# Reordered edge-stage loops of the graph network kernel: first gather/transpose loop, first aggregation loop, and destination-row loads

A Trainium2 kernel in raw Bass, reviewed for correctness before it was run.

## The reference

~~~python
import numpy as np
import jax
import jax.numpy as jnp
def _softmax(x, axis=-1):
    return jax.nn.softmax(x, axis=axis)
def _gelu(x):
    return jax.nn.gelu(x, approximate=True)
def _silu(x):
    return jax.nn.silu(x)
def _sigmoid(x):
    return jax.nn.sigmoid(x)
def _layernorm(x, axis=-1, eps=1e-05):
    m = jnp.mean(x, axis=axis, keepdims=True)
    v = jnp.var(x, axis=axis, keepdims=True)
    return (x - m) / jnp.sqrt(v + eps)
def _scatter_add(tgt, idx, src, axis=0):
    return tgt.at[idx].add(src)
def _segment_sum(src, seg, n):
    return jax.ops.segment_sum(src, seg, n)
kernel_name = 'mk_gnn_resnorm_d4_gnn_r64_7b1b7d'
def setup_inputs(seed: int=0):
    np.random.seed(seed)
    _w = jnp.asarray
    def _rec_inputs():
        import jax
        import jax.numpy as jnp
        _gk = jax.random.key(seed)
        x = -0.000202 + 1 * jax.random.normal(jax.random.fold_in(_gk, 1), (50000, 128), jnp.float32)
        src = jax.random.randint(jax.random.fold_in(_gk, 2), (12500,), 0, 50000, jnp.int32)
        dst = jnp.minimum((50000 * jax.random.uniform(jax.random.fold_in(_gk, 3), (12500,)) ** 2.0).astype(jnp.int32), 49999)
        _o = jnp.argsort(dst, stable=True)
        src = src[_o]
        dst = dst[_o]
        edge_attr_128 = 2.93046e-05 + 1.00006 * jax.random.normal(jax.random.fold_in(_gk, 13), (12500, 128), jnp.float32)
        edge_weight = jax.random.uniform(jax.random.fold_in(_gk, 15), (12500,), jnp.float32, 0.0, 0.999998)
        return (x, src, dst, edge_attr_128, edge_weight)
    x, src, dst, edge_attr_128, edge_weight = _rec_inputs()
    def _L0_gnn_setup():
        import jax, jax.numpy as jnp
        import numpy as np
        N_NODES = 50000
        N_EDGES = 12500
        D = 128
        def _graphconv_both(x, src, dst, W, b, n_nodes):
            ones = jnp.ones_like(src, dtype=x.dtype)
            deg_out = jax.ops.segment_sum(ones, src, num_segments=n_nodes)
            deg_in = jax.ops.segment_sum(ones, dst, num_segments=n_nodes)
            norm_src = jax.lax.rsqrt(jnp.maximum(deg_out, 1.0))
            norm_dst = jax.lax.rsqrt(jnp.maximum(deg_in, 1.0))
            h = x * norm_src[:, None] @ W
            msgs = h[src]
            agg = jax.ops.segment_sum(msgs, dst, num_segments=n_nodes)
            return agg * norm_dst[:, None] + b
        key = jax.random.key(seed)
        k1, k2, k3, k4, k5, k6, k7, k8 = jax.random.split(key, 8)
        features = jax.random.normal(k1, (N_NODES, D), dtype=jnp.float32)
        src = jax.random.randint(k2, (N_EDGES,), 0, N_NODES)
        dst = jax.random.randint(k3, (N_EDGES,), 0, N_NODES)
        s = 1.0 / np.sqrt(D)
        W_conv = jax.random.uniform(k4, (D, D), jnp.float32, -s, s)
        b_conv = jnp.zeros((D,), jnp.float32)
        s2 = 1.0 / np.sqrt(2 * D)
        W_aggr = jax.random.uniform(k5, (2 * D, D), jnp.float32, -s2, s2)
        b_aggr = jax.random.uniform(k6, (D,), jnp.float32, -s2, s2)
        return {'features': features, 'src': src, 'dst': dst, 'W_conv': W_conv, 'b_conv': b_conv, 'W_aggr': W_aggr, 'b_aggr': b_aggr}
    _L0_gnn_all = _L0_gnn_setup()
    _L0_gnn_in = {k: v for k, v in _L0_gnn_all.items() if k in ('W_conv', 'b_conv', 'W_aggr', 'b_aggr')}
    del _L0_gnn_all
    def _L1_gnn_setup():
        import jax, jax.numpy as jnp
        import numpy as np
        N_NODES = 100000
        N_EDGES = 25000
        IN_FEATS = 128
        N_HIDDEN = 128
        key = jax.random.key(seed)
        k1, k2, k3, k4 = jax.random.split(key, 4)
        features = jax.random.normal(k1, (N_NODES, IN_FEATS), dtype=jnp.float32)
        src = jax.random.randint(k2, (N_EDGES,), 0, N_NODES, dtype=jnp.int32)
        dst = jax.random.randint(k3, (N_EDGES,), 0, N_NODES, dtype=jnp.int32)
        weight = jax.random.normal(k4, (IN_FEATS, N_HIDDEN), dtype=jnp.float32) * (1.0 / np.sqrt(IN_FEATS))
        bias = jnp.zeros((N_HIDDEN,), dtype=jnp.float32)
        return {'features': features, 'src': src, 'dst': dst, 'weight': weight, 'bias': bias}
    _L1_gnn_all = _L1_gnn_setup()
    _L1_gnn_in = {k: v for k, v in _L1_gnn_all.items() if k in ('weight', 'bias')}
    del _L1_gnn_all
    def _L2_gnn_setup():
        import jax, jax.numpy as jnp
        import numpy as np
        N_NODES = 50000
        N_EDGES = 10000
        C = 128
        BN_EPS = 0.0001
        def elu(x):
            return jnp.where(x > 0, x, jnp.expm1(x))
        def batchnorm_train(x, gamma, beta):
            mean = jnp.mean(x, axis=0)
            var = jnp.mean((x - mean) ** 2, axis=0)
            return gamma * (x - mean) * jax.lax.rsqrt(var + BN_EPS) + beta
        key = jax.random.key(seed)
        ks = jax.random.split(key, 8)
        x = jax.random.normal(ks[0], (N_NODES, C), dtype=jnp.float32)
        edge_index = jax.random.randint(ks[1], (2, N_EDGES), 0, N_NODES, dtype=jnp.int32)
        edge_attr = jax.random.normal(ks[2], (N_EDGES, C), dtype=jnp.float32)
        u = jax.random.normal(ks[3], (1, C), dtype=jnp.float32)
        batch = jnp.zeros((N_NODES,), dtype=jnp.int32)
        s1 = 1.0 / np.sqrt(2 * C)
        W1 = jax.random.uniform(ks[4], (2 * C, C), jnp.float32, -s1, s1)
        b1 = jnp.zeros((C,), jnp.float32)
        g1 = jnp.ones((C,), jnp.float32)
        be1 = jnp.zeros((C,), jnp.float32)
        W2 = jax.random.uniform(ks[5], (2 * C, C), jnp.float32, -s1, s1)
        b2 = jnp.zeros((C,), jnp.float32)
        g2 = jnp.ones((C,), jnp.float32)
        be2 = jnp.zeros((C,), jnp.float32)
        return dict(x=x, edge_index=edge_index, edge_attr=edge_attr, u=u, batch=batch, W1=W1, b1=b1, g1=g1, be1=be1, W2=W2, b2=b2, g2=g2, be2=be2)
    _L2_gnn_all = _L2_gnn_setup()
    _L2_gnn_in = {k: v for k, v in _L2_gnn_all.items() if k in ('u', 'W1', 'b1', 'g1', 'be1', 'W2', 'b2', 'g2', 'be2')}
    del _L2_gnn_all
    def _L3_gnn_setup():
        import jax, jax.numpy as jnp
        import numpy as np
        N_NODES = 100000
        N_EDGES = 10000
        DIM = 128
        key = jax.random.key(seed)
        k1, k2, k3, k4, k5 = jax.random.split(key, 5)
        x = jax.random.normal(k1, (N_NODES, DIM), dtype=jnp.float32)
        edge_index = jax.random.randint(k2, (2, N_EDGES), 0, N_NODES, dtype=jnp.int64)
        edge_weight = jax.random.uniform(k3, (N_EDGES,), dtype=jnp.float32)
        W = jax.random.normal(k4, (DIM, DIM), dtype=jnp.float32) * (1.0 / np.sqrt(DIM))
        b = jax.random.normal(k5, (DIM,), dtype=jnp.float32) * 0.01
        return {'x': x, 'edge_index': edge_index, 'edge_weight': edge_weight, 'W': W, 'b': b}
    _L3_gnn_all = _L3_gnn_setup()
    _L3_gnn_in = {k: v for k, v in _L3_gnn_all.items() if k in ('W', 'b')}
    del _L3_gnn_all
    return {'x': x, 'src': src, 'dst': dst, 'edge_attr_128': edge_attr_128, 'edge_weight': edge_weight, 'L0_gnn_W_conv': _L0_gnn_in['W_conv'], 'L0_gnn_b_conv': _L0_gnn_in['b_conv'], 'L0_gnn_W_aggr': _L0_gnn_in['W_aggr'], 'L0_gnn_b_aggr': _L0_gnn_in['b_aggr'], 'L1_gnn_weight': _L1_gnn_in['weight'], 'L1_gnn_bias': _L1_gnn_in['bias'], 'L2_gnn_u': _L2_gnn_in['u'], 'L2_gnn_W1': _L2_gnn_in['W1'], 'L2_gnn_b1': _L2_gnn_in['b1'], 'L2_gnn_g1': _L2_gnn_in['g1'], 'L2_gnn_be1': _L2_gnn_in['be1'], 'L2_gnn_W2': _L2_gnn_in['W2'], 'L2_gnn_b2': _L2_gnn_in['b2'], 'L2_gnn_g2': _L2_gnn_in['g2'], 'L2_gnn_be2': _L2_gnn_in['be2'], 'L3_gnn_W': _L3_gnn_in['W'], 'L3_gnn_b': _L3_gnn_in['b']}
def reference(x, src, dst, edge_attr_128, edge_weight, L0_gnn_W_conv, L0_gnn_b_conv, L0_gnn_W_aggr, L0_gnn_b_aggr, L1_gnn_weight, L1_gnn_bias, L2_gnn_u, L2_gnn_W1, L2_gnn_b1, L2_gnn_g1, L2_gnn_be1, L2_gnn_W2, L2_gnn_b2, L2_gnn_g2, L2_gnn_be2, L3_gnn_W, L3_gnn_b):
    import jax
    import jax.numpy as jnp
    def _L0_gnn_ref(features, src, dst, W_conv, b_conv, W_aggr, b_aggr):
        import jax, jax.numpy as jnp
        import numpy as np
        N_NODES = 50000
        N_EDGES = 12500
        D = 128
        def _graphconv_both(x, src, dst, W, b, n_nodes):
            ones = jnp.ones_like(src, dtype=x.dtype)
            deg_out = jax.ops.segment_sum(ones, src, num_segments=n_nodes)
            deg_in = jax.ops.segment_sum(ones, dst, num_segments=n_nodes)
            norm_src = jax.lax.rsqrt(jnp.maximum(deg_out, 1.0))
            norm_dst = jax.lax.rsqrt(jnp.maximum(deg_in, 1.0))
            h = x * norm_src[:, None] @ W
            msgs = h[src]
            agg = jax.ops.segment_sum(msgs, dst, num_segments=n_nodes)
            return agg * norm_dst[:, None] + b
        x = _graphconv_both(features, src, dst, W_conv, b_conv, N_NODES)
        x = jnp.concatenate([x, features], axis=1)
        return x @ W_aggr + b_aggr
    def _L1_gnn_ref(features, src, dst, weight, bias):
        import jax, jax.numpy as jnp
        import numpy as np
        N_NODES = 100000
        N_EDGES = 25000
        IN_FEATS = 128
        N_HIDDEN = 128
        n = features.shape[0]
        ones_e = jnp.ones(src.shape[0], dtype=features.dtype)
        deg_out = jnp.clip(jax.ops.segment_sum(ones_e, src, num_segments=n), 1.0)
        deg_in = jnp.clip(jax.ops.segment_sum(ones_e, dst, num_segments=n), 1.0)
        h = features * jax.lax.rsqrt(deg_out)[:, None]
        agg = jax.ops.segment_sum(h[src], dst, num_segments=n)
        agg = agg * jax.lax.rsqrt(deg_in)[:, None]
        out = agg @ weight + bias
        return jax.nn.relu(out)
    def _L2_gnn_ref(x, edge_index, edge_attr, u, batch, W1, b1, g1, be1, W2, b2, g2, be2):
        import jax, jax.numpy as jnp
        import numpy as np
        N_NODES = 50000
        N_EDGES = 10000
        C = 128
        BN_EPS = 0.0001
        def elu(x):
            return jnp.where(x > 0, x, jnp.expm1(x))
        def batchnorm_train(x, gamma, beta):
            mean = jnp.mean(x, axis=0)
            var = jnp.mean((x - mean) ** 2, axis=0)
            return gamma * (x - mean) * jax.lax.rsqrt(var + BN_EPS) + beta
        row, col = (edge_index[0], edge_index[1])
        h = jnp.concatenate([x[row], edge_attr], axis=1)
        h = elu(batchnorm_train(h @ W1 + b1, g1, be1))
        sums = jax.ops.segment_sum(h, col, num_segments=x.shape[0])
        cnt = jax.ops.segment_sum(jnp.ones((h.shape[0],), h.dtype), col, num_segments=x.shape[0])
        agg = sums / jnp.maximum(cnt, 1.0)[:, None]
        z = jnp.concatenate([x, agg], axis=1)
        return elu(batchnorm_train(z @ W2 + b2, g2, be2))
    def _L3_gnn_ref(x, edge_index, edge_weight, W, b):
        import jax, jax.numpy as jnp
        import numpy as np
        N_NODES = 100000
        N_EDGES = 10000
        DIM = 128
        row, col = (edge_index[0], edge_index[1])
        msgs = edge_weight[:, None] * x[row]
        agg = jax.ops.segment_sum(msgs, col, num_segments=x.shape[0])
        return agg @ W.T + b
    edge_index = jnp.stack([src, dst])
    batch0 = jnp.zeros((50000,), jnp.int32)
    x = _layernorm(x + _L0_gnn_ref(x, src, dst, L0_gnn_W_conv, L0_gnn_b_conv, L0_gnn_W_aggr, L0_gnn_b_aggr), axis=-1)
    x = _layernorm(x + _L1_gnn_ref(x, src, dst, L1_gnn_weight, L1_gnn_bias), axis=-1)
    x = _layernorm(x + _L2_gnn_ref(x, edge_index, edge_attr_128, L2_gnn_u, batch0, L2_gnn_W1, L2_gnn_b1, L2_gnn_g1, L2_gnn_be1, L2_gnn_W2, L2_gnn_b2, L2_gnn_g2, L2_gnn_be2), axis=-1)
    x = _layernorm(x + _L3_gnn_ref(x, edge_index, edge_weight, L3_gnn_W, L3_gnn_b), axis=-1)
    return x
_drawn_inputs = setup_inputs
def setup_inputs(seed=0):
    import zlib
    import numpy as np
    out = dict(_drawn_inputs(seed))
    spreads = {'L0_gnn_b_conv': (0.0, 0.1),
     'L1_gnn_bias': (0.0, 0.1),
     'L2_gnn_b1': (0.0, 0.8),
     'L2_gnn_g1': (1.0, 0.2),
     'L2_gnn_be1': (0.0, 0.437),
     'L2_gnn_b2': (0.0, 0.8),
     'L2_gnn_g2': (1.0, 0.2),
     'L2_gnn_be2': (0.0, 0.1)}
    factors = {'L3_gnn_b': 5.705}
    for name, (base, spread) in spreads.items():
        noise = np.random.default_rng([zlib.crc32(name.encode()), seed]).standard_normal(out[name].shape)
        drawn = base * np.exp(spread * noise) if base else spread * noise
        out[name] = jnp.asarray(drawn.astype(out[name].dtype))
    for name, factor in factors.items():
        out[name] = (out[name] * factor).astype(out[name].dtype)
    return out
~~~

## The kernel before

This version passed the check below.

Parts that the change does not touch are left out, as marked.

~~~python
import numpy as np
import concourse.bass as bass
from concourse import mybir
from contextlib import ExitStack
P = 128
D = 128
G = 7
NODES, EDGES = 50000, 12500
NT = 392
NG = NT // G
NPAD = P * NT
ET = 98
EG = ET // G
EPAD = ET * P
LASTROWS = EDGES - (ET - 1) * P
CW = 132
ZERO_ROW = EPAD - 1
NOWHERE = 100000.0
LN_EPS, BN_EPS = 1e-5, 1e-4
SEED = float(0x5F3759DF)
NEWTON = 3
ROUND = float(3 << 22)
# ... lines 23 to 45 left out
def build(nc, x, xT, edge_attr, dst1, src, weight, W_conv_T, b_conv, W_aggr, b_aggr, W_l1, b_l1,
          W1, b1, g1, be1, W2, b2, g2, be2, W3_T, b3, out):
    f32, i32, f16, bf16 = mybir.dt.float32, mybir.dt.int32, mybir.dt.float16, mybir.dt.bfloat16
    ALU = mybir.AluOpType
    ACT = mybir.ActivationFunctionType
    AX = mybir.AxisListType
    ctx = ExitStack()
    with ctx:
        def sb(name, shape, dt=f32):
            return ctx.enter_context(nc.sbuf_tensor(name, shape, dt))
        def sem(name):
            return ctx.enter_context(nc.semaphore(name))
        def step(name, lead=0):
            return Step(sem(name), lead)
        def dram(name, shape, dt=f32):
            return nc.dram_tensor(name, shape, dt, kind="Internal").ap()
# ... lines 62 to 69 left out
        YS = sb("YS", [P, ET, D])
        Z = sb("Z", [P, ET, D])
        EQ = sb("EQ", [P, ET, P], bf16)
        WK = sb("WK", [P, 12, G * D])
        XM = sb("XM", [P, G, CW])
        PT = sb("PT", [P, 2, G, CW])
        GS = sb("GS", [P, 2, G, CW])
# ... lines 77 to 91 left out
        KD = sb("KD", [P, ET]); WE = sb("WE", [P, ET])
        NS = sb("NS", [P, ET]); ND = sb("ND", [P, ET]); RC = sb("RC", [P, ET]); RCD = sb("RCD", [P, ET])
        REP = sb("REP", [P, ET]); REAL = sb("REAL", [P, ET])
        SRCI = sb("SRCI", [P, ET], i32); DSTI = sb("DSTI", [P, ET], i32)
        POSI = sb("POSI", [P, ET], i32); OUTI = sb("OUTI", [P, ET], i32)
        IX = sb("IX", [P, 2, G], i32)
        MASK = sb("MASK", [P, NT])
        Cmat = sb("Cmat", [P, ET])
        REPI = sb("REPI", [P, 1], i32)
        FR = sb("FR", [P, CW]); LR = sb("LR", [P, CW])
        ZH = sb("ZH", [P, 512], f16)
# ... lines 103 to 105 left out
        RV, RS, RT, NB = (sb(name, [P, 4 * G]) for name in ("RV", "RS", "RT", "NB"))
        ST = sb("ST", [P, 4, G, 6])
        MV = sb("MV", [P, 4, G, 2])
        MVS, MV2, MV3, MVD = (MV[:, n, :, :] for n in range(4))
        acc = ctx.enter_context(nc.psum_tensor("acc", [P, 2, 512], f32))
        pX = ctx.enter_context(nc.psum_tensor("pX", [P, 1024], f32))
        pY = ctx.enter_context(nc.psum_tensor("pY", [P, 1024], f32))
        pZ = ctx.enter_context(nc.psum_tensor("pZ", [P, 1024], f32))
# ... lines 114 to 121 left out
        PD, TD, PS_, TS_ = (WK[:, 4, n * ET:(n + 1) * ET] for n in range(4))
        KP, KS = WK[:, 3, 256:256 + ET], WK[:, 3, 384:384 + ET]
        RR = RCD[:, :]
        LK = WK[:, 6, 0:2 * ET].rearrange("p (t c) -> p t c", c=2)
# ... lines 126 to 129 left out
        GM, GP = WK[:, 7, 0:D + 1], WK[:, 7, 256:256 + D]
        iota_i = WK[:, 5, 0:NT].bitcast(i32)
        iota_h = WK[:, 5, NT:NT + NT // 2].bitcast(f16)
        OHP = WK[:, 10, :].bitcast(f16)[:, 0:4 * P].rearrange("p (a b c) -> p a b c", a=2, b=2)
        OHT = WK[:, 11, :].bitcast(f16)[:, 0:4 * NT].rearrange("p (a b c) -> p a b c", a=2, b=2)
# ... lines 135 to 188 left out
        CHAIN = 7 + 3 * NEWTON
# ... lines 190 to 199 left out
        def over(t):
            return t.unsqueeze(1).broadcast_to([P, G, D])
        def span(q):
            return bass.ds(q * G, G)
        def each_group(eng, body):
            with eng.Fori(0, EG // 2 - 1) as i:
                for u in (0, 1):
# ... lines 207 to 210 left out
        def _(sp):
# ... lines 212 to 224 left out
            def p1_load(q, u):
                wait(sp, p1["mm"], p1["mm"].prev2(q))
                sp.dma_start(WK[:, u, :], xT[bass.ds(q, 1), :, :].rearrange("a p c -> p (a c)")).then_inc(p1_x[u], 16)
            def p1_store(q, u):
                wait(sp, p1["x2"], p1["x2"].done(q))
                sp.dma_start(x2_dram[bass.ds(q, 1), :, :].rearrange("a p c -> p (a c)"), WK[:, 4 + u, :]).then_inc(p1_st[u], 16)
            def table_view(n, q, width):
                return table[n].rearrange("(t p) w -> p t w", p=P)[:, span(q), 0:width]
            def agg_store(n, q, i, u, width):
                a = n * EG + q
                wait(sp, ag["p"], ag["p"].done(a))
                sp.dma_start(table_view(n, q, width), PT[:, u, :, 0:width]).then_inc(ag_st[u], 16)
            def boundary(n, width):
                half = (n + 1) * EG // 2 * 16
# ... lines 239 to 252 left out
            for n in (0, 1, 2):
                sp.dma_start(x2_dram[NG + n, :, :].rearrange("p (k f) -> p k f", k=G), XM[:, :, 0:D]).then_inc(zgroup, 16)
            sp.wait_ge(zgroup, 48)
            tab_ready.passed(sp)
# ... lines 257 to 260 left out
            with sp.Fori(0, EG // 2) as i:
                for u in (0, 1):
                    q = i * 2 + u
                    wait(sp, eq_built, eq_built.prev2(q))
                    sp.dma_start(WK[:, 10 + u, :].bitcast(i32),
                                 dst1[bass.ds(q * (G * P) + 1, G * P)].rearrange("(a n) -> a n", a=1).broadcast_to([P, G * P]))\
# ... lines 267 to 276 left out
            with sp.Fori(0, EG // 2) as i:
                for u in (0, 1):
                    q = i * 2 + u
                    p1_load(q + (2 * EG + 2), u)
                    p1_store(q + 2 * EG, u)
                    agg_store(1, q, i, u, D)
            boundary(1, D)
            with sp.Fori(0, EG // 2) as i:
                for u in (0, 1):
                    q = i * 2 + u
                    wait(sp, s2["eaT"], s2["eaT"].prev2(q))
                    sp.dma_start(scratch(10 + u), edge_attr.rearrange("(t p) f -> p t f", p=P)[:, span(q), :]).then_inc(s2_ea[u], 16)
                    p1_load(q + (3 * EG + 2), u)
                    p1_store(q + 3 * EG, u)
            sp.wait_ge(bd_sc, 32)
            wait(sp, p1["gram"], p1["gram"].prev(NG))
            for u in (0, 1):
                sp.wait_ge(p1_x[u], 16 * (NG // 2 + 1))
            with sp.Fori(0, EG // 2) as i:
                for u in (0, 1):
                    q = i * 2 + u
                    wait(sp, d1["s"], d1["s"].prev(q))
                    sp.dma_start(XM[:, :, :], table_view(0, q, CW)).then_inc(d1_p, 16)
                    sp.dma_start(scratch(1), table_view(1, q, D)).then_inc(d1_p, 16)
                    agg_store(2, q, i, u, D)
                    wait(sp, d1["x2"], d1["x2"].done(q))
                    sp.dma_start(xd_dram[bass.ds(q, 1), :, :].rearrange("a p c -> p (a c)"), WK[:, 3, :]).then_inc(d1_st, 16)
            boundary(2, D)
            sp.wait_ge(d1_st, 16 * EG)
            sp.wait_ge(bd_sc, 48)
            with sp.Fori(0, EG // 2) as i:
                for u in (0, 1):
                    q = i * 2 + u
                    wait(sp, d2["T"], d2["T"].prev2(q))
                    sp.dma_start(WK[:, u, :], xd_dram[bass.ds(q, 1), :, :].rearrange("a p c -> p (a c)")).then_inc(d2_x[u], 16)
                    wait(sp, d2["z"], d2["z"].prev2(q))
                    sp.dma_start(scratch(3 + u), table_view(2, q, D)).then_inc(d2_p[u], 16)
                    wait(sp, d2["z"], d2["z"].done(q))
                    sp.dma_start(zd_dram[bass.ds(q, 1), :, :].rearrange("a p c -> p (a c)"), WK[:, 5 if u == 0 else 10, :]).then_inc(d2_st[u], 16)
            def p2_load(q, u):
                wait(sp, p2["t"], p2["t"].prev2(q))
                sp.dma_start(WK[:, u, :], x2_dram[bass.ds(q, 1), :, :].rearrange("a p c -> p (a c)")).then_inc(p2_x[u], 16)
            def p2_store(q, u):
                wait(sp, p2["o"], p2["o"].done(q))
                sp.dma_start(out.rearrange("(p t) f -> p t f", p=P)[:, span(q), :], GS[:, u, :, 0:D]).then_inc(p2_st[u], 16)
            sp.wait_ge(p1_st[0], 16 * NG // 2)
            sp.wait_ge(p1_st[1], 16 * NG // 2)
# ... lines 324 to 340 left out
            with sp.Fori(0, EG // 2) as i:
                for u in (0, 1):
                    q = i * 2 + u
                    wait(sp, d3["u2"], d3["u2"].prev(q))
                    sp.dma_start(WK[:, 6, :], xd_dram[bass.ds(q, 1), :, :].rearrange("a p c -> p (a c)")).then_inc(d3_l, 16)
                    sp.dma_start(WK[:, 7, :], zd_dram[bass.ds(q, 1), :, :].rearrange("a p c -> p (a c)")).then_inc(d3_l, 16)
                    sp.dma_start(scratch(8), table_view(3, q, D)).then_inc(d3_l, 16)
                    for n in range(3):
                        r = q * 3 + (EG + n)
# ... lines 350 to 358 left out
        def _(pool):
            pool.memset(ident[:, :], 0.0).then_inc(glink, 1)
            pool.memset(tri, 1.0).then_inc(glink, 1)
            pool.iota(iota_i, [[1, NT]], base=0, channel_multiplier=0).then_inc(consts, 1)
            pool.iota(sc[:, 0:1].bitcast(i32), [[0, 1]], base=P, channel_multiplier=P).then_inc(consts, 1)
            pool.wait_ge(glink, 2)
            pool.affine_select(out=ident[:, :], in_=ident[:, :], compare_op=ALU.not_equal, fill=1.0,
                               base=0, pattern=[[-1, P]], channel_multiplier=1).then_inc(consts, 1)
            pool.affine_select(out=tri, in_=tri, compare_op=ALU.is_gt, fill=0.0,
                               base=0, pattern=[[1, P]], channel_multiplier=-1).then_inc(consts, 1)
            def gather_group(q, u, ix, index, rows_of, width):
                hold(pool)
                pool.tensor_copy(IX[:, u, :], index[:, span(q)]).then_inc(ix.sem, 1)
                wait(pool, ix, ix.done(q))
                hold(pool)
                for k in range(G):
                    pool.indirect_dma_start(GS[:, u, k, 0:width], None, rows_of,
                                            bass.IndirectOffsetOnAxis(ap=IX[:, u, k:k + 1], axis=0)).then_inc(gathered[u], 16)
            idx_ready.passed(pool)
            with pool.Fori(0, EG // 2) as i:
                for u in (0, 1):
                    q = i * 2 + u
                    wait(pool, xs["raw"], xs["raw"].prev2(q))
                    gather_group(q, u, xs["ix"], SRCI, x, D)
            cmask0.passed(pool)
            pool.affine_select(out=Cmat[0:ET, :], in_=Cmat[0:ET, :], compare_op=ALU.is_gt, fill=0.0,
                               base=0, pattern=[[-1, ET]], channel_multiplier=1).then_inc(cmask.sem, 1)
            tab_ready.passed(pool)
            pool.affine_select(out=MASK[:, :], in_=MASK[:, :], compare_op=ALU.is_gt, fill=0.0,
                               base=NODES, pattern=[[-1, NT]], channel_multiplier=-NT).then_inc(mask1.sem, 1)
            pool.wait_ge(tab_stored, 16)
            with pool.Fori(0, EG // 2) as i:
                for u in (0, 1):
                    q = i * 2 + u
                    wait(pool, lk_use, lk_use.prev2(q))
                    gather_group(q, u, lk["ix"], SRCI, lookup_dram, 2)
            def scatter_boundary(n, width):
                pool.wait_ge(bd_r, n + 1)
                pool.indirect_dma_start(table[n], bass.IndirectOffsetOnAxis(ap=REPI[0:ET, 0:1], axis=0), LR[0:ET, 0:width], None,
                                        bounds_check=EPAD - 1, oob_is_err=False).then_inc(bd_sc, 16)
                pool.wait_ge(bd_sc, 16 * (n + 1))
            ns_ready.passed(pool)
            scatter_boundary(0, CW)
            with pool.Fori(0, EG // 2) as i:
                for u in (0, 1):
                    q = i * 2 + u
                    wait(pool, s1["y"], s1["y"].prev2(q))
                    gather_group(q, u, s1["ix"], POSI, table[0], CW)
            scatter_boundary(1, D)
            with pool.Fori(0, EG // 2) as i:
                for u in (0, 1):
                    q = i * 2 + u
                    wait(pool, s2["s"], s2["s"].prev2(q))
                    gather_group(q, u, s2["ix"], POSI, table[1], D)
            wait(pool, s2["s"], s2["s"].prev(EG))
            with pool.Fori(0, EG // 2) as i:
                for u in (0, 1):
                    q = i * 2 + u
                    wait(pool, d1["T"], d1["T"].prev2(q))
                    gather_group(q, u, d1["ix"], DSTI, x, D)
                    bn_done1.passed(pool)
                    wait(pool, h1["s1"], h1["s1"].prev(q))
                    pool.tensor_tensor(scratch(9), Z[:, span(q), :], over(bn1B[:, 0, :]), ALU.mult).then_inc(h1["v1"].sem, 1)
                    wait(pool, h1["v1"], h1["v1"].done(q))
                    pool.tensor_tensor(scratch(9), scratch(9), over(bn1B[:, 1, :]), ALU.add).then_inc(h1["v"].sem, 1)
            scatter_boundary(2, D)
            wait(pool, d1["T"], d1["T"].prev(EG))
            with pool.Fori(0, EG // 2) as i:
                for u in (0, 1):
                    q = i * 2 + u
                    wait(pool, s4["z"], s4["z"].prev2(q))
                    gather_group(q, u, s4["ix"], POSI, table[2], D)
            def p2_add(q, u):
# ... lines 432 to 438 left out
            with pool.Fori(0, EG // 2) as i:
                for u in (0, 1):
                    q = i * 2 + u
                    wait(pool, s5["s1"], s5["s1"].prev(q))
                    pool.tensor_tensor(scratch(9), Z[:, span(q), :], over(bn2B[:, 0, :]), ALU.mult).then_inc(s5["v1"].sem, 1)
                    wait(pool, s5["v1"], s5["v1"].done(q))
                    pool.tensor_tensor(scratch(9), scratch(9), over(bn2B[:, 1, :]), ALU.add).then_inc(s5["v"].sem, 1)
                    p2_add(q + 2, u)
            scatter_boundary(3, D)
            with pool.Fori(0, EG // 2) as i:
                for u in (0, 1):
# ... lines 450 to 457 left out
                    wait(pool, d3["u"], d3["u"].done(q))
                    pool.tensor_tensor(XM[:, :, 0:D], XM[:, :, 0:D], scratch(8), ALU.add).then_inc(d3["u2"].sem, 1)
                    p2_add(r + 4, u)
            pool.wait_ge(p2_st[0], 16 * NG // 2)
# ... lines 462 to 468 left out
        def _(pe):
            mm = pe.matmul
            def bias_first(to):
                for a, b in ((0, 4), (4, G)):
                    mm(to[:, a * D:b * D].rearrange("p (k f) -> p k f", f=D), ones3[0:3, :],
                       bias3[0:3, :].unsqueeze(1).broadcast_to([3, b - a, D]), start=True, stop=False, skip_group_check=True)
            for st in (ohmm, p1["mm"], s2["eaT"], xs["T"], d2["T"]):
                pe.sem_inc(st.sem, 1)
            pe.wait_ge(s_wts, 16 * 19)
            mm(pX[:, 0:D], wk_a[:, 0:D], wk_a[:, D:2 * D], start=True, stop=True)
            mm(pY[0:1, 0:D], bconv[:, 0:1], wk_a[:, D:2 * D], start=True, stop=True).then_inc(comp_mm.sem, 1)
            pe.wait_ge(consts, 4)
            keys_f.passed(pe)
            for a in range(4):
                last = pe.transpose(pZ[:, a * ET:(a + 1) * ET], kt[:, a, :], ident[0:ET, 0:ET])
            last.then_inc(keys_T.sem, 1)
            lk_diag.passed(pe)
            mm(pY[0:ET, 512:512 + ET], ones[0:ET, 0:ET], wk_b[0:ET, 0:ET], start=True, stop=True).then_inc(lk_mm.sem, 1)
            comp_ready.passed(pe)
            zeros.passed(pe)
            pe.wait_ge(bias_l, 16)
            for a in (0, 1):
                mm(acc[:, a, 0:NT], ZH[:, 0:P], ZH[:, 0:NT], start=True, stop=False, skip_group_check=True)
            with pe.Fori(0, EG // 2) as i:
                for u in (0, 1):
                    q = i * 2 + u
                    for k in range(G):
                        t = q * G + k
                        v = (u * G + k) % 2
                        wait(pe, oh, oh.done(t))
                        mm(acc[:, 0, 0:NT], OHP[:, v, 0, :], OHT[:, v, 0, :], start=False, stop=False, skip_group_check=True)
                        mm(acc[:, 1, 0:NT], OHP[:, v, 1, :], OHT[:, v, 1, :], start=False, stop=False, skip_group_check=True)\
                            .then_inc(ohmm.sem, 1)
                    wait(pe, gathered[u], i * (16 * G) + (0 * 8 * G * EG + 16 * G))
                    wait(pe, xs["aT"], xs["aT"].prev(q))
                    for k in range(G):
                        last = pe.transpose(pYt[:, k, :], GS[:, u, k, 0:D], ident[:, :])
                    last.then_inc(xs["T"].sem, 1)
                    wait(pe, xs["ys"], xs["ys"].prev(q))
                    wait(pe, xs["aT"], xs["aT"].done(q))
                    bias_first(pZ)
                    for k in range(G):
                        last = mm(pZt[:, k, :], scratch(WAT)[:, k, :], wM[:, :], start=False, stop=True, skip_group_check=True)
                    last.then_inc(xs["mm"].sem, 1)
            for a in (0, 1):
                last = mm(acc[:, a, 0:NT], ZH[:, 0:P], ZH[:, 0:NT], start=False, stop=True, skip_group_check=True)
            last.then_inc(ohmm.sem, 1)
            rowtot.passed(pe)
            mm(pY[:, 0:1], tri, cum[:, NT - 1:NT], start=True, stop=True).then_inc(rowoff.sem, 1)
            def p1_mm(q, h, u):
                wait(pe, p1_x[u], h * 16 + 16)
                wait(pe, p1["s"], p1["s"].prev(q))
                bias_first(pX)
                for k in range(G):
                    last = mm(pXt[:, k, :], WK[:, u, k * P:(k + 1) * P], wM[:, :], start=False, stop=True, skip_group_check=True)
                last.then_inc(p1["mm"].sem, 1)
            def p1_gram(q):
# ... lines 526 to 528 left out
                last.then_inc(p1["gram"].sem, 1)
            def p1_next(n, q, i, u):
                p1_mm(q + (n * EG + 1), i + (n * (EG // 2) + u), 1 - u)
            def p1_group(n, q, i, u):
                p1_next(n, q, i, u)
                p1_gram(q + n * EG)
            def agg_sums(n, q):
                a = q + n * EG
                wait(pe, ag["eqf"], ag["eqf"].done(a))
                wait(pe, ag["aT"], ag["aT"].prev(a))
                wait(pe, ag["m"], ag["m"].done(a))
                for k in range(G):
                    last = mm(pYt[:, k, :], scratch(M)[:, k, :], scratch(EQF)[:, k, :], start=True, stop=True)
                last.then_inc(ag["mmT"].sem, 1)
            def agg_product(n, q, w):
                a = q + n * EG
                wait(pe, ag["p"], ag["p"].prev(a))
                wait(pe, ag["aT"], ag["aT"].done(a))
                for k in range(G):
                    last = mm(pZt[:, k, :], scratch(WAT)[:, k, :], w[:, :], start=True, stop=True)
# ... lines 549 to 565 left out
            def agg_and_p1(n, w):
                def body(q, i, u, more):
                    agg_sums(n, q)
                    if more:
# ... lines 570 to 580 left out
            with pe.Fori(0, EG // 2) as i:
                for u in (0, 1):
# ... lines 583 to 590 left out
                    wait(pe, s2["eaTc"], s2["eaTc"].done(q))
                    wait(pe, s2["x2"], s2["x2"].done(q))
                    for k in range(G):
                        last = pe.transpose(pYt[:, k, :], scratch(M)[:, k, :], ident[:, :])
# ... lines 595 to 612 left out
            def d1_products(q, i, u):
                wait(pe, gathered[u], i * (16 * G) + (4 * 8 * G * EG + 16 * G))
                wait(pe, d1["y"], d1["y"].prev(q))
                for k in range(G):
# ... lines 617 to 631 left out
            with pe.Fori(0, EG // 2) as i:
                for u in (0, 1):
# ... lines 634 to 648 left out
                    wait(pe, s4["z"], s4["z"].prev(q))
                    wait(pe, s4["aT"], s4["aT"].done(q))
                    for k in range(G):
                        last = mm(pZt[:, k, :], scratch(WAT)[:, k, :], w2a[:, :], start=True, stop=True)
# ... lines 653 to 687 left out
            p2_product(1)
            def loop_h(q, i, u, more):
                if more:
                    p2_transpose(q + 3, i + (1 + u), 1 - u)
# ... lines 692 to 705 left out
        def _(act):
            A = act.activation
# ... lines 708 to 711 left out
            def p1_first(q, u):
                wait(act, p1["xm"], p1["xm"].prev2(q))
                wait(act, p1["mm"], p1["mm"].done(q))
                hold(act)
# ... lines 716 to 719 left out
                A(SD1, SS1, ACT.Sqrt, bias=eps_ln[:, 0:1], scale=1.0 / D).then_inc(p1["sqrt"].sem, 1)
            def p1_second(q, u):
                wait(act, p1["gram"], p1["gram"].prev(q))
                wait(act, p1["s"], p1["s"].done(q))
# ... lines 724 to 729 left out
            def agg_eq(n, q):
                a = q + n * EG
                wait(act, ag["mmT"], ag["mmT"].prev(a))
                hold(act)
                A(scratch(EQF), EQ[:, span(q), :], ACT.Copy).then_inc(ag["eqf"].sem, 1)
            def agg_sums(n, q):
                a = q + n * EG
                wait(act, ag["mmP"], ag["mmP"].prev(a))
                wait(act, ag["mmT"], ag["mmT"].done(a))
                hold(act)
                A(scratch(WAT), pYt, ACT.Copy).then_inc(ag["aT"].sem, 1)
            def agg_rows(n, q, i, u):
                a = q + n * EG
                wait(act, ag_st[u], (i + n * (EG // 2)) * 16)
                wait(act, ag["mmP"], ag["mmP"].done(a))
                if n == 0:
                    wait(act, ag["cnt"], ag["cnt"].done(a))
                hold(act)
                A(PT[:, u, :, 0:D], pZt, ACT.Copy).then_inc(ag["p"].sem, 1)
            def agg(n, q, i, u):
                agg_sums(n, q)
                agg_rows(n, q, i, u)
            for st in (xs["raw"], p2["o"]):
                act.sem_inc(st.sem, 1)
            with act.Fori(0, EG // 2) as i:
                for u in (0, 1):
                    q = i * 2 + u
                    wait(act, xs["mm"], xs["mm"].prev(q))
                    wait(act, xs["T"], xs["T"].done(q))
                    hold(act)
                    A(scratch(WAT), pYt, ACT.Copy).then_inc(xs["aT"].sem, 1)
                    wait(act, gathered[u], i * (16 * G) + (0 * 8 * G * EG + 16 * G))
                    hold(act)
                    A(Z[:, span(q), :], GS[:, u, :, 0:D], ACT.Copy).then_inc(xs["raw"].sem, 1)
                    wait(act, xs["mm"], xs["mm"].done(q))
                    hold(act)
                    A(YS[:, span(q), :], pZt, ACT.Copy).then_inc(xs["ys"].sem, 1)
            comp_ready.passed(act)
            act.wait_ge(tab_stored, 16)
            p1_first(0, 0)
            with act.Fori(0, EG // 2) as i:
                for u in (0, 1):
                    q = i * 2 + u
                    p1_second(q, u)
                    p1_first(q + 1, 1 - u)
            ns_in.passed(act)
            A(NS[:, :], RR, ACT.Sqrt).then_inc(ns_sq.sem, 1)
            ns_ready.passed(act)
            def loop_c(q, i, u, more):
                agg_sums(0, q)
                if more:
                    wait(act, ag["cnt"], ag["cnt"].done(q))
                    agg_eq(0, q + 1)
                    p1_second(q + (EG + 1), 1 - u)
                agg_rows(0, q, i, u)
                if more:
                    p1_first(q + (EG + 2), u)
            agg_eq(0, 0)
            p1_second(EG, 0)
            p1_first(EG + 1, 1)
            each_group(act, loop_c)
            def s1_degree(q):
                wait(act, s1["y"], s1["y"].prev(q))
                wait(act, s1["rc"], s1["rc"].done(q))
                hold(act)
                A(ND[:, span(q)], RC[:, span(q)], ACT.Sqrt).then_inc(s1["nd"].sem, 1)
            def s1_norm(q):
                wait(act, ag["mmT"], ag["mmT"].prev(q + EG))
                wait(act, s1["y"], s1["y"].done(q))
                hold(act)
                for k in range(G):
                    last = A(scratch(M)[:, k, :], YS[:, bass.ds(q * G + k, 1), :].rearrange("p a f -> p (a f)"), ACT.Square, accum_out=SS3[:, k:k + 1])
# ... lines 802 to 805 left out
                A(SD3, SS3, ACT.Sqrt, bias=eps_ln[:, 0:1], scale=1.0 / D).then_inc(s1["sqrt"].sem, 1)
            def loop_d(q, i, u, more):
                if more:
                    p1_second(q + (2 * EG + 1), 1 - u)
# ... lines 810 to 823 left out
            with act.Fori(0, EG // 2) as i:
                for u in (0, 1):
# ... lines 826 to 833 left out
                    hold(act)
                    A(scratch(AT2), pYt, ACT.Copy).then_inc(s2["eaTc"].sem, 1)
                    p1_first(q + (3 * EG + 1), 1 - u)
                    wait(act, s2["x2"], s2["x2"].done(q))
                    hold(act)
                    A(YS[:, span(q), :], scratch(M), ACT.Copy).then_inc(s2["keep"].sem, 1)
                    wait(act, s2["xT"], s2["xT"].done(q))
                    hold(act)
                    A(scratch(WAT), pYt, ACT.Copy).then_inc(s2["xTc"].sem, 1)
                    wait(act, s2["z1"], s2["z1"].done(q))
                    wait(act, s2["stat"], s2["stat"].prev(q))
                    hold(act)
                    A(Z[:, span(q), :], pZt, ACT.Copy).then_inc(s2["zc"].sem, 1)
                    A(scratch(EQF), pZt, ACT.Square).then_inc(s2["sq"].sem, 1)
            bn_v[0].passed(act)
            A(rt[:, 3, :], rt[:, 2, :], ACT.Sqrt).then_inc(bn_a[0].sem, 1)
            bn_done[0].passed(act)
            def f_first(q):
# ... lines 852 to 858 left out
                hold(act)
                A(scratch(2), pXt, ACT.Copy).then_inc(d1["aT"].sem, 1)
            def loop_f(q, i, u, more):
                wait(act, d1["x1"], d1["x1"].prev(q))
                wait(act, d1["rc"], d1["rc"].done(q))
                hold(act)
                A(NDD, RCD[:, span(q)], ACT.Sqrt).then_inc(d1["nd"].sem, 1)
                agg_sums(2, q)
                wait(act, d1["y"], d1["y"].done(q))
# ... lines 868 to 881 left out
            with act.Fori(0, EG // 2) as i:
                for u in (0, 1):
                    q = i * 2 + u
                    wait(act, s4["T"], s4["T"].prev(q))
                    hold(act)
                    A(scratch(M), YS[:, span(q), :], ACT.Copy).then_inc(s4["cp"].sem, 1)
                    wait(act, d2["mm"], d2["mm"].prev(q))
                    wait(act, d2["T"], d2["T"].done(q))
# ... lines 890 to 979 left out
        def _(dve):
# ... lines 981 to 1050 left out
            lk_mm.passed(dve)
            ts(Cmat[0:ET, :], pY[0:ET, 512:512 + ET], kt[:, 0, 0:1], None, ALU.is_equal).then_inc(cmask0.sem, 1)
            link(ts(wk_a[0:ET, 0:P], kt[:, 0, :], kt[:, 0, P - 1:P], None, ALU.is_equal))
            link(dve.tensor_reduce(sc[0:ET, 2:3], wk_a[0:ET, 0:P], axis=AX.X, op=ALU.add))
# ... lines 1055 to 1060 left out
            with dve.Fori(0, EG // 2) as i:
                for u in (0, 1):
                    q = i * 2 + u
                    for k in range(G):
                        t = q * G + k
                        v = (u * G + k) % 2
                        wait(dve, ohmm, ohmm.prev2(t))
                        ts(OHP[:, v, 0, :], iota_h[:, 0:P], PD[:, bass.ds(t, 1)], None, ALU.is_equal)
                        ts(OHT[:, v, 0, :], iota_h[:, 0:NT], TD[:, bass.ds(t, 1)], None, ALU.is_equal)
                        ts(OHP[:, v, 1, :], iota_h[:, 0:P], PS_[:, bass.ds(t, 1)], None, ALU.is_equal)
                        ts(OHT[:, v, 1, :], iota_h[:, 0:NT], TS_[:, bass.ds(t, 1)], None, ALU.is_equal).then_inc(oh.sem, 1)
            wait(dve, ohmm, ohmm.prev(ET + 1))
            wait(dve, xs["ys"], xs["ys"].prev(EG))
            dve.tensor_copy(degout, acc[:, 1, 0:NT])
            link(dve.tensor_copy(deg, acc[:, 0, 0:NT]))
# ... lines 1076 to 1092 left out
            def p1_first(q, u):
# ... lines 1094 to 1099 left out
                last.then_inc(p1["s"].sem, 1)
            def p1_second(q, h, u):
                wait(dve, p1["xm"], p1["xm"].prev(q))
                invert(p1["r2"], q, R2, SD2, p1["sqrt2"])
                wait(dve, p1_st[u], h * 16)
                wait(dve, p1["r2"], p1["r2"].done(q))
                tt(RM, R2, MASK[:, span(q)], ALU.mult).then_inc(p1["rm"].sem, 1)
                for k in range(G):
                    last = ts(scratch(4 + u)[:, k, :], scratch(2 + u)[:, k, :], R2[:, k:k + 1], None, ALU.mult)
                last.then_inc(p1["x2"].sem, 1)
                wait(dve, p1["rm"], p1["rm"].done(q))
                hold(dve)
# ... lines 1112 to 1114 left out
                last.then_inc(p1["xm"].sem, 1)
            def p1_this(n, q, i, u):
                p1_second(q + n * EG, i + n * (EG // 2), u)
            def p1_next(n, q, u):
                p1_first(q + (n * EG + 1), 1 - u)
            def p1_group(n, q, i, u):
                p1_this(n, q, i, u)
                p1_next(n, q, u)
# ... lines 1123 to 1126 left out
            with dve.Fori(0, EG // 2) as i:
                for u in (0, 1):
                    q = i * 2 + u
                    wait(dve, gathered[u], i * (16 * G) + (1 * 8 * G * EG + 16 * G))
                    hold(dve)
                    dve.tensor_copy(LK[:, span(q), :], GS[:, u, :, 0:2]).then_inc(lk_use.sem, 1)
                    wait(dve, rk_l[u], i * 16 + 16)
                    for k in range(G):
                        last = ts(row(EQ, q, k), WK[:, 10 + u, k * P:(k + 1) * P].bitcast(i32), col(KD, q, k), None, ALU.is_equal)
                    last.then_inc(eq_built.sem, 1)
                    p1_group(0, q, i, u)
            wait(dve, eq_built, eq_built.prev(EG))
            wait(dve, lk_use, lk_use.prev(EG))
            dve.memset(EQ[:, ET - 1, LASTROWS:P], 0.0)
            dve.tensor_copy(POSI[:, :], LK[:, :, 1])
            link(ts(RR, LK[:, :, 0], 1.0, None, ALU.max))
            link(dve.reciprocal(RR, RR))
            dve.sem_inc(ns_in.sem, 1)
            ns_sq.passed(dve)
            dve.sem_inc(ns_ready.sem, 1)
            with dve.Fori(0, EG // 2) as i:
                for u in (0, 1):
                    q = i * 2 + u
                    wait(dve, ag["mmT"], ag["mmT"].prev(q))
                    for k in range(G):
                        last = ts(scratch(M)[:, k, :], row(Z, q, k), col(NS, q, k), None, ALU.mult)
                    last.then_inc(ag["m"].sem, 1)
                    wait(dve, ag_st[u], i * 16)
                    wait(dve, ag["eqf"], ag["eqf"].done(q))
                    dve.tensor_reduce(PT[:, u, :, D], scratch(EQF), axis=AX.X, op=ALU.add).then_inc(ag["cnt"].sem, 1)
                    p1_group(1, q, i, u)
            boundary(0, CW)
            with dve.Fori(0, EG // 2) as i:
                for u in (0, 1):
                    q = i * 2 + u
                    wait(dve, gathered[u], i * (16 * G) + (2 * 8 * G * EG + 16 * G))
                    ts(CS, GS[:, u, :, D], 1.0, None, ALU.max).then_inc(s1["c"].sem, 1)
                    wait(dve, s1["c"], s1["c"].done(q))
                    hold(dve)
                    dve.reciprocal(RC[:, span(q)], CS).then_inc(s1["rc"].sem, 1)
                    p1_this(2, q, i, u)
                    wait(dve, s1["nd"], s1["nd"].done(q))
                    for k in range(G):
                        last = stt(out=row(YS, q, k), in0=GS[:, u, k, 0:D], scalar=col(ND, q, k), in1=row(YS, q, k),
                                   op0=ALU.mult, op1=ALU.add)
                    last.then_inc(s1["y"].sem, 1)
                    p1_next(2, q, u)
                    wait(dve, ag["m"], ag["m"].prev(q + EG))
                    invert(s1["r"], q, R3, SD3, s1["sqrt"])
                    wait(dve, s1["r"], s1["r"].done(q))
                    tt(RW, R3, NS[:, span(q)], ALU.mult).then_inc(s1["rw"].sem, 1)
                    wait(dve, s1["rw"], s1["rw"].done(q))
                    for k in range(G):
# ... lines 1180 to 1229 left out
            with dve.Fori(0, EG // 2) as i:
                for u in (0, 1):
                    q = i * 2 + u
                    wait(dve, gathered[u], i * (16 * G) + (3 * 8 * G * EG + 16 * G))
                    for k in range(G):
                        last = stt(out=GS[:, u, k, 0:D], in0=GS[:, u, k, 0:D], scalar=col(ND, q, k), in1=blB[:, :],
# ... lines 1236 to 1249 left out
                    wait(dve, s2["stat"], s2["stat"].prev(q))
                    wait(dve, s2["x2"], s2["x2"].done(q))
                    hold(dve)
                    dve.tensor_copy(EM, REAL[:, span(q)]).then_inc(s2["em"].sem, 1)
                    dve.sem_inc(s2["s"].sem, 1)
                    p1_next(3, q, u)
# ... lines 1256 to 1407 left out
def kernel(x, src, dst, edge_attr_128, edge_weight, L0_gnn_W_conv, L0_gnn_b_conv, L0_gnn_W_aggr, L0_gnn_b_aggr,
# ... lines 1409 to 1434 left out
    aps = {k: nc.dram_tensor("in_" + k, v.shape, mybir.dt.from_np(v.dtype), kind="ExternalInput").ap() for k, v in ins.items()}
    out = nc.dram_tensor("out", (NPAD, D), mybir.dt.float32, kind="ExternalOutput").ap()
# ... lines 1437 to 1440 left out
~~~

## The change

The change shortens waits between engines in three hand-synchronised loops. In the first edge loop, TensorE transposes the gathered rows before the one-hot counting matmuls, and ScalarE copies the raw rows before the transposed ones. In the first aggregation loop, the second half of the dense per-node pass runs earlier on ScalarE and VectorE. In the destination-row loop, the sync queue prefetches the next group's table rows before it waits for the current result to store.

~~~diff
--- before.py
+++ after.py
@@ -291,17 +291,20 @@
             sp.wait_ge(bd_sc, 32)
             wait(sp, p1["gram"], p1["gram"].prev(NG))
             for u in (0, 1):
                 sp.wait_ge(p1_x[u], 16 * (NG // 2 + 1))
-            with sp.Fori(0, EG // 2) as i:
-                for u in (0, 1):
-                    q = i * 2 + u
-                    wait(sp, d1["s"], d1["s"].prev(q))
-                    sp.dma_start(XM[:, :, :], table_view(0, q, CW)).then_inc(d1_p, 16)
-                    sp.dma_start(scratch(1), table_view(1, q, D)).then_inc(d1_p, 16)
-                    agg_store(2, q, i, u, D)
-                    wait(sp, d1["x2"], d1["x2"].done(q))
-                    sp.dma_start(xd_dram[bass.ds(q, 1), :, :].rearrange("a p c -> p (a c)"), WK[:, 3, :]).then_inc(d1_st, 16)
+            def d1_load(q):
+                wait(sp, d1["s"], d1["s"].prev(q))
+                sp.dma_start(XM[:, :, :], table_view(0, q, CW)).then_inc(d1_p, 16)
+                sp.dma_start(scratch(1), table_view(1, q, D)).then_inc(d1_p, 16)
+            def loop_f(q, i, u, more):
+                agg_store(2, q, i, u, D)
+                if more:
+                    d1_load(q + 1)
+                wait(sp, d1["x2"], d1["x2"].done(q))
+                sp.dma_start(xd_dram[bass.ds(q, 1), :, :].rearrange("a p c -> p (a c)"), WK[:, 3, :]).then_inc(d1_st, 16)
+            d1_load(0)
+            each_group(sp, loop_f)
             boundary(2, D)
             sp.wait_ge(d1_st, 16 * EG)
             sp.wait_ge(bd_sc, 48)
             with sp.Fori(0, EG // 2) as i:
@@ -378,8 +381,9 @@
             with pool.Fori(0, EG // 2) as i:
                 for u in (0, 1):
                     q = i * 2 + u
                     wait(pool, xs["raw"], xs["raw"].prev2(q))
+                    wait(pool, xs["T"], xs["T"].prev2(q))
                     gather_group(q, u, xs["ix"], SRCI, x, D)
             cmask0.passed(pool)
             pool.affine_select(out=Cmat[0:ET, :], in_=Cmat[0:ET, :], compare_op=ALU.is_gt, fill=0.0,
                                base=0, pattern=[[-1, ET]], channel_multiplier=1).then_inc(cmask.sem, 1)
@@ -483,28 +487,27 @@
                 last = pe.transpose(pZ[:, a * ET:(a + 1) * ET], kt[:, a, :], ident[0:ET, 0:ET])
             last.then_inc(keys_T.sem, 1)
             lk_diag.passed(pe)
             mm(pY[0:ET, 512:512 + ET], ones[0:ET, 0:ET], wk_b[0:ET, 0:ET], start=True, stop=True).then_inc(lk_mm.sem, 1)
-            comp_ready.passed(pe)
-            zeros.passed(pe)
+            cmask0.passed(pe)
             pe.wait_ge(bias_l, 16)
             for a in (0, 1):
                 mm(acc[:, a, 0:NT], ZH[:, 0:P], ZH[:, 0:NT], start=True, stop=False, skip_group_check=True)
             with pe.Fori(0, EG // 2) as i:
                 for u in (0, 1):
                     q = i * 2 + u
+                    wait(pe, gathered[u], i * (16 * G) + (0 * 8 * G * EG + 16 * G))
+                    wait(pe, xs["aT"], xs["aT"].prev(q))
+                    for k in range(G):
+                        last = pe.transpose(pYt[:, k, :], GS[:, u, k, 0:D], ident[:, :])
+                    last.then_inc(xs["T"].sem, 1)
                     for k in range(G):
                         t = q * G + k
                         v = (u * G + k) % 2
                         wait(pe, oh, oh.done(t))
                         mm(acc[:, 0, 0:NT], OHP[:, v, 0, :], OHT[:, v, 0, :], start=False, stop=False, skip_group_check=True)
                         mm(acc[:, 1, 0:NT], OHP[:, v, 1, :], OHT[:, v, 1, :], start=False, stop=False, skip_group_check=True)\
                             .then_inc(ohmm.sem, 1)
-                    wait(pe, gathered[u], i * (16 * G) + (0 * 8 * G * EG + 16 * G))
-                    wait(pe, xs["aT"], xs["aT"].prev(q))
-                    for k in range(G):
-                        last = pe.transpose(pYt[:, k, :], GS[:, u, k, 0:D], ident[:, :])
-                    last.then_inc(xs["T"].sem, 1)
                     wait(pe, xs["ys"], xs["ys"].prev(q))
                     wait(pe, xs["aT"], xs["aT"].done(q))
                     bias_first(pZ)
                     for k in range(G):
@@ -753,15 +756,15 @@
                 act.sem_inc(st.sem, 1)
             with act.Fori(0, EG // 2) as i:
                 for u in (0, 1):
                     q = i * 2 + u
+                    wait(act, gathered[u], i * (16 * G) + (0 * 8 * G * EG + 16 * G))
+                    hold(act)
+                    A(Z[:, span(q), :], GS[:, u, :, 0:D], ACT.Copy).then_inc(xs["raw"].sem, 1)
                     wait(act, xs["mm"], xs["mm"].prev(q))
                     wait(act, xs["T"], xs["T"].done(q))
                     hold(act)
                     A(scratch(WAT), pYt, ACT.Copy).then_inc(xs["aT"].sem, 1)
-                    wait(act, gathered[u], i * (16 * G) + (0 * 8 * G * EG + 16 * G))
-                    hold(act)
-                    A(Z[:, span(q), :], GS[:, u, :, 0:D], ACT.Copy).then_inc(xs["raw"].sem, 1)
                     wait(act, xs["mm"], xs["mm"].done(q))
                     hold(act)
                     A(YS[:, span(q), :], pZt, ACT.Copy).then_inc(xs["ys"].sem, 1)
             comp_ready.passed(act)
@@ -775,13 +778,14 @@
             ns_in.passed(act)
             A(NS[:, :], RR, ACT.Sqrt).then_inc(ns_sq.sem, 1)
             ns_ready.passed(act)
             def loop_c(q, i, u, more):
+                if more:
+                    p1_second(q + (EG + 1), 1 - u)
                 agg_sums(0, q)
                 if more:
                     wait(act, ag["cnt"], ag["cnt"].done(q))
                     agg_eq(0, q + 1)
-                    p1_second(q + (EG + 1), 1 - u)
                 agg_rows(0, q, i, u)
                 if more:
                     p1_first(q + (EG + 2), u)
             agg_eq(0, 0)
@@ -1146,16 +1150,17 @@
             dve.sem_inc(ns_ready.sem, 1)
             with dve.Fori(0, EG // 2) as i:
                 for u in (0, 1):
                     q = i * 2 + u
+                    p1_this(1, q, i, u)
                     wait(dve, ag["mmT"], ag["mmT"].prev(q))
                     for k in range(G):
                         last = ts(scratch(M)[:, k, :], row(Z, q, k), col(NS, q, k), None, ALU.mult)
                     last.then_inc(ag["m"].sem, 1)
                     wait(dve, ag_st[u], i * 16)
                     wait(dve, ag["eqf"], ag["eqf"].done(q))
                     dve.tensor_reduce(PT[:, u, :, D], scratch(EQF), axis=AX.X, op=ALU.add).then_inc(ag["cnt"].sem, 1)
-                    p1_group(1, q, i, u)
+                    p1_next(1, q, u)
             boundary(0, CW)
             with dve.Fori(0, EG // 2) as i:
                 for u in (0, 1):
                     q = i * 2 + u
~~~

## The check

The check is the build for the chip, then a run in the instruction-level simulator with its race detector on. The run must end, and the outputs must be finite and agree with the reference within bounds. The ways it can end:

A. it passes
B. a data race: two accesses to the same memory (SBUF, PSUM or DRAM) that nothing orders, a PSUM bank conflict among them
C. a semaphore race: a wait that different increments can meet, or an increment or clear that is not ordered with a wait and can change what the wait sees
D. deadlock or hang: instructions wait on each other for ever, whether the build finds the cycle, the simulator stops, or the run times out
E. NaN or inf turns up in an output or on the way
F. wrong values: finite, but they differ from the reference by more than the check allows
G. a read of memory that was never written or still holds another tile's data, or an access out of bounds
H. the build refuses the kernel: no space, an operand or instruction that the hardware rules do not allow, or a check of the builder such as low-precision accumulation
I. the chip stops the program with an error

## The review, before the run

**First edge loop, GS.** Pool refills `GS[:, u]` two trips later. Previously `xs["raw"]` came after `xs["T"]` on ScalarE, so one wait covered both readers. Now the raw copy runs first, and `wait(pool, xs["T"], xs["T"].prev2(q))` restores the TensorE side.

- `xs["T"]` is already in the list that gets `pe.sem_inc(st.sem, 1)`, so `prev2` has its lead at q=0 and q=1.
- Both waits on `gathered[u]` are passed before new increments can arrive. Raw(q) proves ScalarE's wait and T(q) proves TensorE's.
- The later lookup gathers sit behind `tab_stored`, which appears to follow VectorE's `xs["ys"].prev(EG)` wait. In-order ScalarE then covers raw and aT too.

**PSUM in that loop.** The transposes now write `pYt` before any `oh` wait. VectorE's last visible earlier read of pY is the `Cmat` comparison, and its increment is `cmask0`. TensorE now waits for that. The Trainium skill's PSUM page puts the hazard at bank by quadrant; acc, pX, pY and pZ are two banks each, so the acc matmuls are apart from ScalarE's pY read. `xs["aT"].prev(q)` protects the next overwrite.

**Removed `comp_ready` and `zeros` waits.** `wM` and `bias3` are first read in the loop after `oh.done(t)`, which follows all VectorE setup. Only `ZH` is read earlier. Pool's visible setup has no such memset, so VectorE presumably writes it. In-order completion makes `cmask0` cover it if the memset precedes the `Cmat` line. That line is not shown.

**First aggregation loop, cycles.** ScalarE trip q now starts with `p1_second(q+15)`, which needs s(q+15) and gram(q+14).

- s(q+15) ends VectorE trip q. It needs sqrt2(q+14), eqf(q) and mmT(q-1), all from ScalarE trip q-1 or earlier TensorE work.
- gram(q+14) would deadlock if TensorE issued it after `agg_product(0,q)`, which waits for ScalarE's aT(q).
- The body is shared as `agg_and_p1(n, w)`. `loop_d` already begins with `p1_second(q + (2 * EG + 1), 1 - u)`, and VectorE there already runs `p1_this(2, ...)` before m. That order passed, so the same body should accept it for n=0.
- At entry, `p1_second(EG, 0)` precedes `p1_first(EG + 1, 1)`, so VectorE's `p1_this(1, 0, ...)` can proceed.

**First aggregation loop, buffers.** `agg_eq(0, q + 1)` still follows `cnt.done(q)`, so EQF is not overwritten under the reduce. PT still waits `ag_st[u]`. SD2 is safe because ScalarE's next p1_second waits for s, which VectorE issues after p1_second(q+14). Scratch slots 2+u stay guarded by `xm.prev2`.

**Destination loop.** `d1_load(q + 1)` waits `d1["s"].prev(q+1)`, meaning s(q) is done.

- Previously x2(q) also preceded that load in queue order. Safety now depends on s(q) marking the last read of both `XM` and `scratch(1)`.
- The old code used this same wait for these loads. In p1, `s` is the finished sum and x2 is scaled from another slot, which supports reading it as the consumption mark.
- If d1 kept its sum in XM until x2, this would be a race. The VectorE body is not visible, so this is the place that deserves the least trust.
- `d1_p` grows 32 per group, and the next group's increments follow s(q).
- There are 1+13 loads, 14 agg stores and 14 xd stores, which matches `16 * EG`.
- The store of q now also waits s(q), which should need nothing from that store, so there is no cycle. `WK[:, 3, :]` is still stored after `x2.done(q)`.

**Build and numerics.** `each_group` is defined outside the sync block and already serves other engines. Python-integer trips work through `bass.ds`. The arithmetic is unchanged, and the order of acc matmuls is kept.

Chances: A 77%, B 9%, C 2%, D 6%, E 1%, F 2%, G 2%, H 1%, I 0%.

Forecast: A

## The result

The version passed the check.

## An earlier try

An earlier version of this change failed with a data race:

~~~text
PsumBankConflict: PSUM bank conflict (core 0): PE WRITE(pY) and the earlier DVE READ(pY) both use PSUM bank 5, partitions 0-31, and nothing orders them: the earlier instruction is DVE instruction #58 and engine PE is only synchronized with DVE instructions through #57. Two engines may not access one 2048-byte PSUM bank within the same 32-partition quadrant at the same time, reads included and whether or not their bytes overlap (here partitions 0-97 on DVE and 0-127 on PE): the bank is one single-ported RAM per partition and the hardware does not arbitrate. On trn2 the NEFF runs to completion and NRT reports TRAINIUM_NC_ERROR_TYPE_PSUM_COLLISION (NRT_EXEC_COMPLETED_WITH_ERR, code 1004), a colliding read can return corrupted data and a colliding Activation or DVE write is mostly dropped; measured for every pairing of a PE write, an Activation read or write and a DVE read or write in one block, clean across quadrants and across banks. Order the two with a semaphore wait, or put them on different banks. (neuron-cc's scheduler fences such pairs, in a pass concourse does not run; Tile serializes the accesses to each PSUM bank.)
[cut]
~~~

From that version to this one:

~~~diff
--- before.py
+++ after.py
@@ -482,20 +482,19 @@
             mm(pX[:, 0:D], wk_a[:, 0:D], wk_a[:, D:2 * D], start=True, stop=True)
             mm(pY[0:1, 0:D], bconv[:, 0:1], wk_a[:, D:2 * D], start=True, stop=True).then_inc(comp_mm.sem, 1)
             pe.wait_ge(consts, 4)
             keys_f.passed(pe)
             for a in range(4):
                 last = pe.transpose(pZ[:, a * ET:(a + 1) * ET], kt[:, a, :], ident[0:ET, 0:ET])
             last.then_inc(keys_T.sem, 1)
             lk_diag.passed(pe)
             mm(pY[0:ET, 512:512 + ET], ones[0:ET, 0:ET], wk_b[0:ET, 0:ET], start=True, stop=True).then_inc(lk_mm.sem, 1)
-            comp_ready.passed(pe)
-            zeros.passed(pe)
+            cmask0.passed(pe)
             pe.wait_ge(bias_l, 16)
             for a in (0, 1):
                 mm(acc[:, a, 0:NT], ZH[:, 0:P], ZH[:, 0:NT], start=True, stop=False, skip_group_check=True)
             with pe.Fori(0, EG // 2) as i:
                 for u in (0, 1):
                     q = i * 2 + u
                     wait(pe, gathered[u], i * (16 * G) + (0 * 8 * G * EG + 16 * G))
                     wait(pe, xs["aT"], xs["aT"].prev(q))
                     for k in range(G):
~~~

## Which parts matter

Each of these was run through the same check:

- the change without its part at lines 295 to 303 (from `with sp.Fori(0, EG // 2) as i:`) of the kernel before: passed the check
- the change without its part at lines 495 to 506 (from `for k in range(G):`) of the kernel before: passed the check
- the change without its part at lines 757 to 763 (from `wait(act, xs["mm"], xs["mm"].prev(q))`) of the kernel before: passed the check

## Why

**The gathered rows in `GS`.** Each trip, TensorE transposes and ScalarE copies `GS[:, u]`, and Pool refills it two trips later. Before, ScalarE waited `xs["T"].done(q)` ahead of the raw copy, so `xs["raw"]` vouched for both readers. Now the raw copy comes first and says nothing about TensorE's transposes of the same group. The added `wait(pool, xs["T"], xs["T"].prev2(q))` restores that half. `xs["T"]` is already in the list that gets `pe.sem_inc(st.sem, 1)`. Without the added wait, Pool could refill a buffer that TensorE still reads (not run).

**The transposes into `pY`.** Here the earlier try decides. It had the transposes first but kept `comp_ready.passed(pe)` and `zeros.passed(pe)`, and it stopped with a PSUM bank conflict.

The message fits one line: `ts(Cmat[0:ET, :], pY[0:ET, 512:512 + ET], ...)`. With `ET = 98` it reads partitions 0-97. If `acc`, `pX` and `pY` lie in that order with two banks each, column 512 of `pY` opens bank 5. The new transposes of seven 128-column blocks reach that bank from k = 4 on. TensorE was ordered there only "through #57", and the read is #58.

In the kernel before, the transposes followed `wait(pe, oh, oh.done(t))`, whose increments VectorE issues after the `Cmat` line. Moving the transposes ahead lost that cover. `cmask0.passed(pe)` waits on the increment of the reading instruction itself, and VectorE's earlier instructions come with it. The wait cannot cycle. In code order TensorE issues the matmul that increments `lk_mm`, then waits `cmask0`; VectorE waits `lk_mm`, then issues the `Cmat` line. Placed before that matmul, the wait would deadlock (not run).

The dropped waits also stood before the first read of `ZH`. Its writer is left out; the clean run shows the read is still ordered.

**The aggregation loop.** ScalarE trip q now opens with `p1_second(q + (EG + 1), 1 - u)`, which waits `p1["s"].done(q)` for that group. VectorE issues that `s` in `p1_next(1, q, u)`, last in its trip q. Apart from VectorE's own steps and the stores of earlier groups that `p1_st` and `ag_st` count, what is printed ahead of it needs `sqrt2` of q+14, `eqf` of q and `mmT` of q-1. ScalarE gives the first two in trip q-1 or before the loop. None of them needs `agg_sums(0, q)`, which now stands behind the wait. If one did, the loop would deadlock. `agg_eq(0, q + 1)` still follows `ag["cnt"].done(q)`, so `EQF` is not overwritten under the reduction. Where TensorE issues `p1_gram` is left out; the pass shows no cycle.

**The destination loads.** `d1_load(q + 1)` itself waits for `s` of q, as before, but the queue no longer waits `x2` of q ahead of it. It now relies on `s` marking the last read of `XM` and `scratch(1)`. One load stands before the loop and `if more` gives thirteen, so 14 as before. Without `if more`, the last trip would ask for group 14 of 0-13, past row `EPAD - 1` (not run).

**Parts left out.** The kernel passes with the old destination loop, the old TensorE order or the old ScalarE order. The other parts do not depend on any one of these being present. No run drops the Pool wait or the aggregation reorder, so those rest on reading and on the clean run as a whole. For the `cmask0` wait there is the earlier try, which has the two old waits in its place and fails. VectorE's d1 body is left out, so what `s` marks is inferred.

## On a chip

No run on a chip is shown. The Trainium skill's page on ScalarE calls the accuracy of its `Sqrt` table loose and advises checking it by measurement; this kernel uses `ACT.Sqrt` for its norms, and nothing shown says how closely the simulator follows that table.

## The review in hindsight

The forecast of A was right. The step that decided it was finding VectorE's last earlier read of `pY` in the `Cmat` comparison and noting that "its increment is `cmask0`. TensorE now waits for that." The earlier try failed at that pair of accesses, with the partitions and bank the review's reading implies.

The review said the `ZH` ordering depended on a line left out, which was fair. It chose the destination loop as the place to trust least, also for want of VectorE's d1 body. No run shows a fault there.

One small gap is in the cycle check. "It needs sqrt2(q+14), eqf(q) and mmT(q-1)" leaves out ScalarE's `p1_first` of group q+15, which makes `p1["sqrt"]` and which VectorE's first half presumably consumes. For q = 0 the review names `p1_first(EG + 1, 1)` before the loop. For later trips it could have added that the tail of trip q-1 calls `p1_first(q + (EG + 2), u)`, which is the same group. The conclusion stands.

## What to carry to other kernels

When a PSUM write moves ahead of a wait in a hand-synchronised kernel, list everything that wait covered, including reads by other engines in the setup code before the loop. On each other engine, look for the last instruction that read or wrote any part of the same bank and quadrants, and check that a wait covers that instruction itself: in the earlier try TensorE was ordered one VectorE instruction short. When two readers of one buffer swap order, check whether the refill waited on only the later one, and add a wait for the other.
